# A change to a kernel

A Trainium2 kernel in raw Bass. Each change is traced through the code before it is run; then its result is given, and at the end why.

## The inputs

From the reference program:

~~~python
kernel_name = 'mk_adj_preln_d1_adj_r2_001c57'
_drawn_inputs = setup_inputs
def setup_inputs(seed: int=0):
    np.random.seed(seed)
    _w = jnp.asarray
    def _rec_inputs():
        import jax
        import jax.numpy as jnp
        _gk = jax.random.key(seed)
        x = 7.22e-05 + 1 * jax.random.normal(jax.random.fold_in(_gk, 1), (32, 256, 1024), jnp.float32)
        _a = jax.random.bernoulli(jax.random.fold_in(_gk, 2), 0.03125, (256, 256))
        _a = jnp.logical_or(_a, jnp.swapaxes(_a, -1, -2))
        _a = jnp.logical_or(_a, jnp.eye(256, dtype=bool))
        _af = _a.astype(jnp.float32)
        _af = _af * jax.random.uniform(jax.random.fold_in(_gk, 3), (256, 256), jnp.float32, 0.05, 0.0885215)
        adj = _af
        return (x, adj)
    x, adj = _rec_inputs()
    def _L0_gnn_setup():
        import jax, jax.numpy as jnp
        import numpy as np
        B, S, N = (8, 256, 1024)
        HID = 256
        K = 8
        def _construct_adj(x, k):
            Bn, Sn, Nn = x.shape
            fv = x.mean(axis=1)
            nf = fv / jnp.linalg.norm(fv, axis=1, keepdims=True)
            sim = nf[:, :, None] * nf[:, None, :]
            kk = min(k, Nn - 1)
            _, idx = jax.lax.top_k(sim, kk + 1)
            idx = idx[..., 1:]
            b_ix = jnp.arange(Bn)[:, None, None]
            r_ix = jnp.arange(Nn)[None, :, None]
            adj = jnp.zeros((Bn, Nn, Nn), x.dtype).at[b_ix, r_ix, idx].set(1.0)
            adj = jnp.maximum(adj, jnp.swapaxes(adj, 1, 2))
            d = jnp.arange(Nn)
            adj = adj.at[:, d, d].set(1.0)
            return adj
        def _gc(x, adj, W, b):
            deg = adj.sum(axis=2, keepdims=True)
            deg = jnp.where(deg == 0, jnp.ones_like(deg), deg)
            h = x @ W.T + b
            return jnp.einsum('bij,bjh->bih', adj / deg, h)
        key = jax.random.key(seed)
        k0, k1, k2 = jax.random.split(key, 3)
        x = jax.random.normal(k0, (B, S, N), jnp.float32)
        W1 = jax.random.normal(k1, (HID, S), jnp.float32) * 0.02
        b1 = jnp.zeros((HID,), jnp.float32)
        W2 = jax.random.normal(k2, (S, HID), jnp.float32) * 0.02
        b2 = jnp.zeros((S,), jnp.float32)
        return {'x': x, 'W1': W1, 'b1': b1, 'W2': W2, 'b2': b2}
    _L0_gnn_all = _L0_gnn_setup()
    _L0_gnn_in = {k: v for k, v in _L0_gnn_all.items() if k in ('b1', 'b2')}
    del _L0_gnn_all
    return {'x': x, 'adj': adj, 'L0_gnn_b1': _L0_gnn_in['b1'], 'L0_gnn_b2': _L0_gnn_in['b2']}
def setup_inputs(seed=0):
    import zlib
    import numpy as np
    out = dict(_drawn_inputs(seed))
    spreads = {'L0_gnn_b1': (0.0, 0.341), 'L0_gnn_b2': (0.0, 0.1)}
    factors = {}
    for name, (base, spread) in spreads.items():
        noise = np.random.default_rng([zlib.crc32(name.encode()), seed]).standard_normal(out[name].shape)
        drawn = base * np.exp(spread * noise) if base else spread * noise
        out[name] = jnp.asarray(drawn.astype(out[name].dtype))
    for name, factor in factors.items():
        out[name] = (out[name] * factor).astype(out[name].dtype)
    return out
~~~

## The kernel

This version passes the check below. Parts that the changes do not touch are left out, as marked.

~~~python
from contextlib import ExitStack
import numpy as np
import concourse.bass as bass
from concourse import mybir
F32 = mybir.dt.float32
F32R = mybir.dt.float32r
BF16 = mybir.dt.bfloat16
U32 = mybir.dt.uint32
ALU = mybir.AluOpType
ACT = mybir.ActivationFunctionType
AX_X = mybir.AxisListType.X
P = 128
KF = 2
S = KF * P
N = 1024
H = 512
G = 4
NX = 4
NR = 3
NH = 8
LEAD = 8
RB = 8
K_TOP = 8
NCLS = 8
NSRC = 9
T_MARK = -1e-30
M_MARK = -4.0
PAST = -5.0
BIG = -(2.0 ** 120)
C_COMMON, C_STATIC = 4, 6
D0 = float(K_TOP + 1)
def class_tables():
    bits = [(c & 1, 1 - (c >> 2), (c >> 1) & 1) for c in range(NCLS)]
    pick = np.array([[(1 - zc) * ms + zc * es for _, ms, es in bits] for zc, _, _ in bits], np.float32)
    adj = np.maximum(pick, pick.T)
    own = 1.0 - np.diag(adj)
    return adj, own
COLS = {}
def constants(n_groups):
# ... lines 40 to 43 left out
    base = np.zeros((P, n_groups))
    for k in range(n_groups):
        base[:, k] = (k * G + quad) * N + np.where((row >= 8) & (row < 16), row - 7, 0)
    parts = [
        ("cls", np.where(row < 16, row % 8, -1.0)[:, None]),
        ("less", np.where((row >= 8) & (row < 16), -1.0, 0.0)[:, None]),
        ("eps", np.full((P, 1), 1e-5)),
        ("adj", np.tile(adj.reshape(1, -1), (P, 1))),
        ("keep_own", np.tile(keep_own.reshape(1, -1), (P, 1))),
        ("own", np.tile(own[None], (P, 1))),
        ("adj_common", np.tile(adj[None, :, C_COMMON] * D0, (P, 1))),
        ("adj_static", np.tile(adj[None, :, C_STATIC], (P, 1))),
        ("pick_n", np.array([[float(p % 32 < NCLS and (p // 32) * NCLS + p % 32 == q) for q in range(G * NCLS)]
# ... lines 57 to 62 left out
    at = 0
# ... lines 64 to 70 left out
def build(nc, x, x_t, w_t, b1, b2, small, staged, out):
    NB = x.shape[0]
    LAST = NB - 1
    GROUPS = NB // G
    S_WID = small.shape[1]
    with ExitStack() as ctx:
        def sb(name, shape, dt=F32):
            return ctx.enter_context(nc.sbuf_tensor(name, shape, dt))
        def pb(name, shape, dt=F32):
            return ctx.enter_context(nc.psum_tensor(name, shape, dt))
        def sem(name):
            return ctx.enter_context(nc.semaphore(name))
        xin = sb("xin", [P, NX, KF, N])
        res = sb("res", [P, NR, KF, N])
        hb = sb("hb", [P, NH, KF, N])
# ... lines 86 to 90 left out
        fv = sb("fv", [P, N + 8])
# ... lines 92 to 95 left out
        w_hi = sb("w_hi", [P, KF, S], F32R)
# ... lines 97 to 99 left out
        bias1 = sb("bias1", [P, KF])
        bias2 = sb("bias2", [P, KF])
        stats = sb("stats", [P, 2, KF, 2, 6])
        mv = sb("mv", [P, 2, KF, 2])
        std = sb("std", [P, KF])
        unit = sb("unit", [P, 2])
        rstd = sb("rstd", [P, KF, RB])
        nmean = sb("nmean", [P, KF, RB])
        h_tot = sb("h_tot", [P, KF, RB])
        best = sb("best", [P, 8])
        dst = sb("dst", [P, G])
        first = sb("first", [P, 8])
        found = sb("found", [P, 8], U32)
# ... lines 113 to 125 left out
        src3 = sb("src3", [P, KF, 2 * NCLS])
        v_hi = sb("v_hi", [P, P], F32R)
        tab = sb("tab", [P, P], F32R)
        ps = [pb(f"ps{u}", [P, H]) for u in range(6)]
        aux = pb("aux", [P, 2 * H])
        V2 = aux[:, 0:P]
        STAT = aux[:, P:P + K_TOP]
        XT = aux[:, H:H + S].rearrange("p (k q e) -> p k q e", k=KF, q=G)
        X1 = aux[:, H + S:H + S + KF * G * NCLS].rearrange("p (m g c) -> p m g c", m=KF, g=G)
        at = H + S + KF * G * NCLS
        DEG = aux[:, at:at + G * NCLS].rearrange("p (g c) -> p g c", g=G)
        RDS = aux[:, at + 32:at + 32 + G]
        SUMS = aux[:, at + 40:at + 40 + KF * G * 3].rearrange("p (k s g) -> p k s g", k=KF, s=3)
        PICK = aux[:, at + 64:at + 64 + K_TOP]
        NBC = aux[:, 2 * H - G * NCLS:2 * H]
        def c_(name):
            a, b = COLS[name]
            return cst[:, a:b]
        def rows_of(b, m):
            a = 32 * ((b % G + 2 * m) % G)
            return slice(a, a + 2 * NCLS)
        def onehot_of(b, m, n):
            return onehot[rows_of(b, m), (b // G) % 2, m, n]
        def half_of(h):
            return slice(h * H, h * H + H)
        x_first = sem("x_first")
        x_loaded = [sem(f"x_loaded{i}") for i in range(NX)]
        res_loaded = [sem(f"res_loaded{i}") for i in range(NR)]
        stored = [sem(f"stored{i}") for i in range(NR)]
        small_loaded = sem("small_loaded")
        w_loaded = sem("w_loaded")
        mask_loaded = sem("mask_loaded")
        bias_loaded = sem("bias_loaded")
        whi_ready = sem("whi_ready")
# ... lines 160 to 162 left out
        std_ready = sem("std_ready")
# ... lines 164 to 166 left out
        fv_done = sem("fv_done")
        fv_copied = sem("fv_copied")
        static_ready = sem("static_ready")
        zero_ready = sem("zero_ready")
        code_ready = sem("code_ready")
# ... lines 172 to 209 left out
        def group_at(t, step):
            k = (t + 1) // G + 1
            return k if (t + 1) % G == step and 1 < k < GROUPS else None
        def nth(b, h):
            return 2 * b + h + 1
        def pair1(b, h):
            i = h if b == 0 else 2 - (4 * b - 1 + 2 * h) % 3
            return ps[2 * i:2 * i + 2]
        def pair2(b, h):
            i = 2 - (4 * b + 2 + 2 * h) % 3
            return ps[2 * i:2 * i + 2]
        @block.sync
        def _(sp):
            x_v = x.rearrange("b (k p) n -> b p k n", p=P)
            out_v = out.rearrange("b (k p) n -> b p k n", p=P)
            def load_x(b):
                if b >= NX:
                    sp.wait_ge(h_ready, b - NX + 1)
                sp.dma_start(xin[:, b % NX], x_v[b]).then_inc(x_loaded[b % NX], 16)
            def load_res(b):
                if b >= NR:
                    sp.wait_ge(stored[b % NR], 16 * (b // NR))
                sp.dma_start(res[:, b % NR], x_v[b]).then_inc(res_loaded[b % NR], 16)
            sp.dma_start(xin[:, 0, 0], x_v[0, :, 0]).then_inc(x_first, 16)
            sp.dma_start(xin[:, 0, 1], x_v[0, :, 1]).then_inc(x_loaded[0], 16)
            sp.dma_start(cst[:], small).then_inc(small_loaded, 16)
            load_x(1)
            sp.dma_start(w[:], w_t.rearrange("(k p) n -> p k n", p=P)).then_inc(w_loaded, 16)
            sp.dma_start(r[:, 0, 0:P], staged).then_inc(mask_loaded, 16)
            sp.dma_start(bias1[:], b1).then_inc(bias_loaded, 16)
            sp.dma_start(bias2[:], b2).then_inc(bias_loaded, 16)
            load_x(2)
            load_x(3)
            for b in range(NX, LEAD):
                load_x(b)
            for b in range(NR):
                load_res(b)
            for b in range(LEAD, LEAD + NX - 1):
                load_x(b)
            for t in range(NB):
                if t + LEAD + NX - 1 < NB:
                    load_x(t + LEAD + NX - 1)
                if t < LAST:
                    sp.wait_ge(out_ready, 4 * t + 4)
                    sp.dma_start(out_v[t], res[:, t % NR]).then_inc(stored[t % NR], 16)
                else:
                    for i in range(4):
                        n, m = half_of(i // 2), i % 2
                        sp.wait_ge(out_ready, 4 * t + i + 1)
                        sp.dma_start(out_v[t, :, m, n], res[:, t % NR, m, n]).then_inc(stored[t % NR], 16)
                if t + NR < NB:
                    load_res(t + NR)
            for i in range(NR):
                sp.wait_ge(stored[i], 16 * ((NB - 1 - i) // NR + 1) + (48 if i == LAST % NR else 0))
        @block.scalar
        def _(act):
            def root(b):
                act.wait_ge(stats_ready, b + 1)
                nc.scalar.activation(std[:], mv[:, b % 2, :, 1], ACT.Sqrt, bias=c_("eps")).then_inc(std_ready, 1)
            def normalise(b, kf):
                a, e = b % NH, b % RB
                if kf == 0:
                    act.wait_ge(norm_ready, b + 1)
                    if b >= NH:
                        act.wait_ge(hlo_ready, nth(b - NH, 1))
                last = nc.scalar.activation(
                    hb[:, a, kf], xin[:, b % NX, kf], ACT.Relu, bias=nmean[:, kf, e:e + 1],
                    scale=rstd[:, kf, e:e + 1], accum_out=h_tot[:, kf, e:e + 1])
                if kf == KF - 1:
                    last.then_inc(h_ready, 1)
                elif b == G - 1:
                    last.then_inc(h_part, 1)
            def take_sums(k):
                act.wait_ge(fv_done, k + 1)
                if k > 0:
                    act.wait_ge(code_ready, 3 * k)
                nc.scalar.activation(fv[:, 1:N], aux[:, 0:N - 1], ACT.Copy).then_inc(fv_copied, 1)
                nc.scalar.activation(fv[:, 0:1], aux[:, N - 1:N], ACT.Copy).then_inc(fv_copied, 1)
            def split_h(b, h):
                n = half_of(h)
                act.wait_ge(h_ready, b + 1)
                if b > 0:
                    act.wait_ge(h_used, nth(b - 1, h))
                nc.scalar.activation(h_hi[:, :, n], hb[:, b % NH, :, n], ACT.Copy).then_inc(hhi_ready, 1)
            def relu(b, h, m):
                k, g, e = b // G, b % G, b % RB
                gp = k % 2
                bank = pair1(b, h)
                if m == 0:
                    if h == 0:
                        act.wait_ge(beta_ready, k + 1)
                    if b > 0:
                        act.wait_ge(rlo_ready, nth(b - 1, h))
                act.wait_ge(l1_done, 2 * nth(b, h) - 1 + m)
                com = dict(bias=beta[:, gp, m, g, 0:1], scale=1.0 / (D0 * D0))
                if h == 0:
# ... lines 306 to 314 left out
            def first_unit():
                for m in range(KF):
                    relu(0, 0, m)
                    act.wait_ge(r_ready, m + 1)
                    nc.scalar.activation(r_hi[:, m, 0:H], r[:, m, 0:H], ACT.Copy).then_inc(
                        rhi_part if m == 0 else rhi_ready, 1)
            def split_r(b, h):
                n = half_of(h)
                act.wait_ge(r_ready, 2 * nth(b, h))
                if b > 0:
                    act.wait_ge(l2_done, 2 * nth(b - 1, h))
                nc.scalar.activation(r_hi[:, :, n], r[:, :, n], ACT.Copy).then_inc(rhi_ready, 1)
            act.wait_ge(unit_ready, 1)
            nc.scalar.activation(unit[:, 1:2], unit[:, 0:1], ACT.Sqrt)
            act.wait_ge(small_loaded, 16)
            for b in range(G):
                root(b)
                normalise(b, 0)
                normalise(b, 1)
                if b == 1:
                    act.wait_ge(w_loaded, 16)
                    nc.scalar.activation(w_hi[:], w[:], ACT.Copy).then_inc(whi_ready, 1)
            root(4)
            split_h(0, 0)
            split_h(0, 1)
            take_sums(0)
            normalise(4, 0)
            root(5)
            normalise(4, 1)
            split_h(1, 0)
            split_h(1, 1)
            normalise(5, 0)
# ... lines 347 to 388 left out
        def _(pool):
            def split_h(b, h):
                n = half_of(h)
                pool.wait_ge(hhi_ready, nth(b, h))
                for kf in range(KF):
                    last = nc.gpsimd.tensor_tensor(h_lo[:, kf, n], hb[:, b % NH, kf, n], h_hi[:, kf, n].bitcast(F32),
                                                   ALU.subtract)
                last.then_inc(hlo_ready, 1)
            def split_r(b, h):
                n = half_of(h)
                for kf in range(KF):
                    if b == 0 and h == 0 and kf == 0:
                        pool.wait_ge(rhi_part, 1)
                    else:
                        pool.wait_ge(rhi_ready, nth(b, h))
                    last = nc.gpsimd.tensor_tensor(r_lo[:, kf, n], r[:, kf, n], r_hi[:, kf, n].bitcast(F32),
                                                   ALU.subtract)
                last.then_inc(rlo_ready, 1)
            def gather(k):
                pool.wait_ge(rows_ready, k + 1)
                if k > 0:
                    pool.wait_ge(xt_done, k)
                nc.gpsimd.indirect_dma_start(
                    out=xg[:], out_offset=None, in_=x_t,
                    in_offset=bass.IndirectOffsetOnAxis(ap=rows[:, 0:1], axis=0)).then_inc(gathered, 16)
            def tables(k):
                gp = k % 2
                mx = mix[:, gp, :, :, 0:NCLS]
                shape = [P, G, NCLS, NCLS]
                pool.wait_ge(deg_ready, k + 1)
                pool.wait_ge(dst_ready, k + 1)
                nc.gpsimd.tensor_tensor(
                    mx[:, :, :, C_STATIC], c_("adj_static").unsqueeze(1).broadcast_to([P, G, NCLS]),
                    dst[:].unsqueeze(2).broadcast_to([P, G, NCLS]),
                    ALU.mult).then_inc(pool_group, 1)
                nc.gpsimd.tensor_copy(mx[:, :, :, C_COMMON],
                                      c_("adj_common").unsqueeze(1).broadcast_to([P, G, NCLS])).then_inc(pool_group, 1)
                pool.wait_ge(pool_group, 4 * k + 2)
                nc.gpsimd.tensor_tensor(
                    mx, mx, c_("keep_own").rearrange("p (c s) -> p c s", c=NCLS).unsqueeze(1).broadcast_to(shape),
                    ALU.add).then_inc(pool_group, 1)
                pool.wait_ge(pool_group, 4 * k + 3)
                nc.gpsimd.tensor_tensor(
                    mx, mx, rdeg[:, gp].unsqueeze(3).broadcast_to(shape), ALU.mult).then_inc(pool_group, 1)
                pool.wait_ge(pool_group, 4 * k + 4)
                nc.gpsimd.tensor_copy(mix[:, gp, :, :, NCLS], mix[:, gp, :, :, C_COMMON]).then_inc(mix_ready, 1)
            pool.wait_ge(mask_loaded, 16)
            nc.gpsimd.tensor_copy(mask[:], r[:, 0, 0:P]).then_inc(mask_ready, 1)
            pool.wait_ge(whi_ready, 1)
            nc.gpsimd.tensor_tensor(w_lo[:], w[:], w_hi[:].bitcast(F32), ALU.subtract).then_inc(wlo_ready, 1)
            split_h(0, 0)
            split_h(0, 1)
            split_h(1, 0)
            gather(0)
            split_h(1, 1)
            tables(0)
            def products(b):
                e, gp, g = b % RB, (b // G) % 2, b % G
                shape = [P, KF, NCLS, NSRC]
                pool.wait_ge(mix_ready, b // G + 1)
                pool.wait_ge(r_ready, 2 * nth(b, 1))
                if b > 0:
                    pool.wait_ge(src3_ready, b)
                nc.gpsimd.tensor_tensor(
                    prod[:], src2[:, :, e].unsqueeze(2).broadcast_to(shape),
                    mix[:, gp, g].unsqueeze(1).broadcast_to(shape), ALU.mult).then_inc(prod_ready, 1)
# ... lines 455 to 472 left out
        def _(pe):
            def first_sums():
                for q in range(G):
                    for kf in range(KF):
                        if q == G - 1 and kf == 0:
                            pe.wait_ge(h_part, 1)
                        else:
                            pe.wait_ge(h_ready, q + 1)
                        for h in range(2):
                            last = nc.tensor.matmul(
                                aux[32 * q:32 * q + 32, half_of(h)], c_("ones")[:, 0:32], hb[:, q, kf, half_of(h)],
                                start=(kf == 0), stop=(kf == KF - 1), tile_position=(0, 32 * q))
                last.then_inc(fv_done, 1)
            def column_sums(k):
                pe.wait_ge(h_ready, G * k + G)
                pe.wait_ge(beta_ready, k)
                for h in range(2):
                    n = half_of(h)
                    for kf in range(KF):
                        for q in range(G):
                            last = nc.tensor.matmul(
                                aux[32 * q:32 * q + 32, n], c_("ones")[:, 0:32], hb[:, (G * k + q) % NH, kf, n],
                                start=(kf == 0), stop=(kf == KF - 1), tile_position=(0, 32 * q))
                last.then_inc(fv_done, 1)
            def transposes(k):
                pe.wait_ge(gathered, 16 * (k + 1))
                pe.wait_ge(fv_copied, 2 * k + 2)
                for kf in range(KF):
                    last = nc.tensor.matmul(aux[:, H + kf * P:H + kf * P + P], xg[:, kf * P:kf * P + P], c_("ident"),
                                            start=True, stop=True, skip_group_check=True)
                last.then_inc(xt_done, 1)
            def spread_counts(k):
                pe.wait_ge(cntd_ready, k + 1)
                nc.tensor.matmul(NBC, c_("ones"), cnt_d[:], start=True, stop=True,
                                 skip_group_check=True).then_inc(cnt_done, 1)
            def class_values(k):
                pe.wait_ge(src1_ready, k + 1)
                for m in range(KF):
                    for kf in range(KF):
                        last = nc.tensor.matmul(X1[:, m].rearrange("p g c -> p (g c)"), w[:, kf, m * P:m * P + P],
                                                src1[:, kf].rearrange("p g c -> p (g c)"),
                                                start=(kf == 0), stop=(kf == KF - 1), skip_group_check=True)
                last.then_inc(x1_done, 1)
            def product_hi(bank, mov, n, rest=None):
                for kf in range(KF):
                    for m in range(KF):
                        if kf == 0 and m == 1 and rest is not None:
                            pe.wait_ge(rest, 1)
                        for wt in (w_hi, w_lo):
                            nc.tensor.matmul(bank[m][:], wt[:, kf, m * P:m * P + P], mov[:, kf, n],
                                             start=(kf == 0 and wt is w_hi), stop=False, skip_group_check=True)
            def product_lo(bank, mov, n):
                for kf in range(KF):
                    for m in range(KF):
                        last = nc.tensor.matmul(bank[m][:], w_hi[:, kf, m * P:m * P + P], mov[:, kf, n],
                                                start=False, stop=False, skip_group_check=True)
                return last
            def layer1(b, h, between=None):
                n = half_of(h)
                bank = pair1(b, h)
                pe.wait_ge(hhi_ready, nth(b, h))
                if b > 1 and h == 0:
                    pe.wait_ge(out_ready, 2 * nth(b - 2, 1))
                elif b > 0 and h == 1:
                    pe.wait_ge(out_ready, 2 * nth(b - 1, 0))
                product_hi(bank, h_hi, n)
                if between is not None:
                    between()
                pe.wait_ge(hlo_ready, nth(b, h))
                product_lo(bank, h_lo, n).then_inc(h_used, 1)
            def masks(b, h):
                pe.wait_ge(onehot_ready, b // G + 1)
                for m in range(KF):
                    q = rows_of(b, m)
                    nc.tensor.matmul(pair1(b, h)[m][:], mask[q, :], onehot_of(b, m, half_of(h)), start=False, stop=True,
                                     tile_position=(q.start, 0), skip_group_check=True).then_inc(l1_done, 1)
            def add_terms(b, h):
                pe.wait_ge(tab_ready, b + 1)
                for m in range(KF):
                    q = rows_of(b, m)
                    nc.tensor.matmul(pair2(b, h)[m][:], tab[q, :], onehot_of(b, m, half_of(h)), start=False, stop=True,
                                     tile_position=(q.start, 0), skip_group_check=True).then_inc(l2_done, 1)
            def layer2(b, h, between=None):
                n = half_of(h)
                bank = pair2(b, h)
                if b == 0 and h == 0:
                    pe.wait_ge(rhi_part, 1)
                    product_hi(bank, r_hi, n, rhi_ready)
                else:
                    pe.wait_ge(rhi_ready, nth(b, h))
                    product_hi(bank, r_hi, n)
                if between is not None:
                    between()
                pe.wait_ge(rlo_ready, nth(b, h))
                product_lo(bank, r_lo, n)
            def class_terms(b):
                pe.wait_ge(src3_ready, b + 1)
                k = min(b // G + 1, GROUPS - 1) if b > 0 else 0
                pe.wait_ge(fv_copied, 2 * k + 2)
                pe.wait_ge(static_ready, k + 1)
                for kf in range(KF):
                    for m in range(KF):
                        q = rows_of(b, m)
                        last = nc.tensor.matmul(
                            V2[q], src3[:, kf], w[:, kf, m * P:m * P + P],
                            start=(kf == 0), stop=(kf == KF - 1), tile_position=(0, q.start), skip_group_check=True)
                last.then_inc(v2_done, 1)
            def first_counts():
                transposes(1)
                spread_counts(1)
            pe.wait_ge(small_loaded, 16)
            first_sums()
            pe.wait_ge(wlo_ready, 1)
            layer1(0, 0)
            layer1(0, 1)
            layer1(1, 0)
            transposes(0)
            spread_counts(0)
            class_values(0)
            pe.wait_ge(mask_ready, 1)
            masks(0, 0)
            masks(0, 1)
            masks(1, 0)
            layer2(0, 0)
            for t in range(LAST):
                def terms():
                    if t > 0 and (t + 1) % G == 0:
                        class_values((t + 1) // G)
                    class_terms(t)
                if t > 0:
                    layer1(t + 1, 0, terms)
                    masks(t + 1, 0)
                else:
                    terms()
                add_terms(t, 0)
                if group_at(t, 0) is not None:
                    column_sums(group_at(t, 0))
                layer2(t, 1)
                if group_at(t, 2) is not None:
                    transposes(group_at(t, 2))
                    spread_counts(group_at(t, 2))
                if t == 2:
                    layer1(t + 1, 1, first_counts)
                else:
                    layer1(t + 1, 1)
                masks(t + 1, 1)
                add_terms(t, 1)
                if t == 0:
                    column_sums(1)
                layer2(t + 1, 0)
            class_terms(LAST)
            layer2(LAST, 1, lambda: add_terms(LAST, 0))
            add_terms(LAST, 1)
        @block.vector
        def _(dve):
            def spreads(b, kf):
                a = b % NX
                if b == 0 and kf == 0:
                    dve.wait_ge(x_first, 16)
                else:
                    dve.wait_ge(x_loaded[a], 16 * (b // NX + 1))
                for h in range(2):
                    last = nc.vector.bn_stats(stats[:, b % 2, kf, h], xin[:, a, kf, half_of(h)])
                if kf == KF - 1:
                    last.then_inc(dve_stats, 1)
            def join(b):
                dve.wait_ge(dve_stats, b + 1)
                for kf in range(KF):
                    last = nc.vector.bn_aggr(mv[:, b % 2, kf], stats[:, b % 2, kf].rearrange("p a b -> p (a b)"))
                last.then_inc(stats_ready, 1)
            def moments(b):
                spreads(b, 0)
                spreads(b, 1)
                join(b)
            def scales(b):
                e = b % RB
                dve.wait_ge(std_ready, b + 1)
                nc.vector.reciprocal(rstd[:, :, e], std[:]).then_inc(dve_rstd, 1)
                dve.wait_ge(dve_rstd, b + 1)
                for kf in range(KF):
                    last = nc.vector.tensor_scalar(nmean[:, kf, e:e + 1], rstd[:, kf, e:e + 1], mv[:, b % 2, kf, 0:1], -1.0,
                                                   ALU.mult, ALU.mult)
                last.then_inc(norm_ready, 1)
            def top_first(k):
                nc.vector.memset(fv[:, N:], PAST)
                dve.wait_ge(fv_copied, 2 * k + 2)
                nc.vector.max(best[:], fv[:, 0:N]).then_inc(dve_top, 1)
                nc.vector.tensor_scalar(STAT, fv[:, 1:K_TOP + 1], 0.0, 6.0, ALU.is_equal, ALU.add).then_inc(static_ready, 1)
                nc.vector.tensor_scalar(code[:], fv[:, 0:N], 0.0, 4.0, ALU.is_equal, ALU.add).then_inc(zero_ready, 1)
            def top_next(k):
                dve.wait_ge(dve_top, 5 * k + 1)
                nc.vector.tensor_copy(first[:, 0:1], best[:, 0:1]).then_inc(dve_top, 1)
                dve.wait_ge(dve_top, 5 * k + 2)
                nc.vector.match_replace(fv[:], first[:], fv[:], T_MARK).then_inc(dve_top, 1)
            def top_best(k):
                dve.wait_ge(dve_top, 5 * k + 3)
                nc.vector.max(best[:], fv[:, 0:N]).then_inc(dve_top, 1)
            def top_rows(k):
                dve.wait_ge(dve_top, 5 * k + 4)
                nc.vector.max_index(found[:], best[:], fv[:, 0:N]).then_inc(dve_pick, 1)
                dve.wait_ge(dve_pick, 4 * k + 1)
                nc.vector.tensor_copy(PICK, found[:]).then_inc(dve_pick, 1)
                dve.wait_ge(dve_pick, 4 * k + 2)
                nc.vector.tensor_tensor(picked[:], PICK, c_("pick_k"), ALU.mult).then_inc(dve_pick, 1)
                dve.wait_ge(dve_pick, 4 * k + 3)
                nc.vector.tensor_reduce(node[:], picked[:], AX_X, ALU.add).then_inc(dve_pick, 1)
                if k > 0:
                    dve.wait_ge(gathered, 16 * k)
                dve.wait_ge(dve_pick, 4 * k + 4)
                nc.vector.tensor_scalar(rows[:], node[:], c_("base")[:, k:k + 1], None, ALU.add).then_inc(rows_ready, 1)
            def top_mark(k):
                nc.vector.match_replace(fv[:, 0:N], best[:], fv[:, 0:N], M_MARK).then_inc(dve_top, 1)
            def codes(k):
                dve.wait_ge(static_ready, k + 1)
                dve.wait_ge(zero_ready, k + 1)
                dve.wait_ge(dve_top, 5 * k + 5)
                nc.vector.scalar_tensor_tensor(code_r[:, K_TOP:N - 1], fv[:, K_TOP + 1:N], 0.0, code[:, K_TOP + 1:N],
                                               ALU.min, ALU.add).then_inc(code_ready, 1)
                nc.vector.scalar_tensor_tensor(code_r[:, 0:K_TOP], fv[:, 1:K_TOP + 1], 0.0, STAT, ALU.min,
                                               ALU.add).then_inc(code_ready, 1)
                nc.vector.scalar_tensor_tensor(code_r[:, N - 1:N], fv[:, 0:1], 0.0, code[:, 0:1], ALU.min,
                                               ALU.add).then_inc(code_ready, 1)
            def group_onehot(k):
                dve.wait_ge(code_ready, 3 * k + 3)
                nc.vector.tensor_scalar(onehot[:, k % 2, 0], code_r[:], c_("cls"), None, ALU.is_equal, ALU.add,
                                        accum_out=cnt[:]).then_inc(counted, 1)
            def group_counts(k):
                dve.wait_ge(counted, k + 1)
                nc.vector.tensor_scalar(cnt_d[:], c_("pick_n"), cnt[:], None, ALU.mult).then_inc(cntd_ready, 1)
            def group_twin(k, i):
                q = slice(64 * i, 64 * i + 64)
                o = slice(64 - 64 * i, 128 - 64 * i)
                last = nc.vector.tensor_scalar(onehot[o, k % 2, 1], code_r[q], c_("cls")[q], None, ALU.is_equal)
                if i == 1:
                    last.then_inc(onehot_ready, 1)
            def group_degrees(k):
                gp = k % 2
                e = slice(G * gp, G * gp + G)
                shape = [P, G, NCLS, NCLS]
                mx = mix[:, gp, :, :, 0:NCLS]
                dve.wait_ge(cnt_done, k + 1)
                nc.vector.tensor_tensor(
                    mx, c_("adj").rearrange("p (c s) -> p c s", c=NCLS).unsqueeze(1).broadcast_to(shape),
                    NBC.rearrange("p (g c) -> p g c", g=G).unsqueeze(2).broadcast_to(shape),
                    ALU.mult).then_inc(dve_deg, 1)
                dve.wait_ge(dve_deg, 4 * k + 1)
                nc.vector.tensor_reduce(DEG, mx, AX_X, ALU.add).then_inc(dve_deg, 1)
                nc.vector.tensor_copy(SUMS[:, :, 0], h_tot[:, :, e])
                dve.wait_ge(dve_deg, 4 * k + 2)
                nc.vector.tensor_tensor(DEG, DEG, c_("own").unsqueeze(1).broadcast_to([P, G, NCLS]),
                                        ALU.add).then_inc(dve_deg, 1)
                dve.wait_ge(dve_deg, 4 * k + 3)
                nc.vector.reciprocal(rdeg[:, gp], DEG).then_inc(deg_ready, 1)
            def group_factors(k):
                gp = k % 2
                nc.vector.tensor_copy(dst[:], DEG[:, :, C_STATIC]).then_inc(dst_ready, 1)
                nc.vector.reciprocal(RDS, DEG[:, :, C_STATIC]).then_inc(dve_deg, 1)
                dve.wait_ge(dve_deg, 4 * k + 4)
                dve.wait_ge(deg_ready, k + 1)
                nc.vector.tensor_tensor(rdeg2[:, gp], RDS, rdeg[:, gp, :, C_STATIC], ALU.mult)
            def group_gathered(k):
                e = slice(G * (k % 2), G * (k % 2) + G)
                shape = [P, KF, G, 16]
                hg = XT[:, :, :, 0:16]
                dve.wait_ge(xt_done, k + 1)
                nc.vector.tensor_tensor(hg, hg, rstd[:, :, e].unsqueeze(3).broadcast_to(shape),
                                        ALU.mult).then_inc(dve_gnorm, 1)
                dve.wait_ge(dve_gnorm, 4 * k + 1)
                nc.vector.tensor_tensor(hg, hg, nmean[:, :, e].unsqueeze(3).broadcast_to(shape),
                                        ALU.add).then_inc(dve_gnorm, 1)
                dve.wait_ge(dve_gnorm, 4 * k + 2)
                nc.vector.tensor_scalar(hg, hg, 0.0, None, ALU.max).then_inc(dve_gnorm, 1)
                dve.wait_ge(dve_gnorm, 4 * k + 3)
                for s in range(2):
                    last = nc.vector.tensor_reduce(SUMS[:, :, 1 + s], hg[:, :, :, 8 * s:8 * s + 8], AX_X, ALU.add)
                last.then_inc(dve_gnorm, 1)
            def group_sources(k):
                gp = k % 2
                dve.wait_ge(dve_gnorm, 4 * k + 4)
                for c, s in ((slice(0, 4), 0), (slice(4, 8, 2), 1), (slice(5, 8, 2), 2)):
                    n = len(range(*c.indices(NCLS)))
                    last = nc.vector.tensor_tensor(
                        src1[:, :, :, c], rdeg[:, gp, :, c].unsqueeze(1).broadcast_to([P, KF, G, n]),
                        SUMS[:, :, s].unsqueeze(3).broadcast_to([P, KF, G, n]), ALU.mult)
                last.then_inc(src1_ready, 1)
            def group_biases(k):
                gp = k % 2
                e = slice(G * gp, G * gp + G)
                dve.wait_ge(x1_done, k + 1)
                if k == 0:
                    dve.wait_ge(bias_loaded, 32)
                nc.vector.tensor_tensor(
                    X1.rearrange("p m g c -> p m (g c)"), X1.rearrange("p m g c -> p m (g c)"),
                    bias1[:].unsqueeze(2).broadcast_to([P, KF, G * NCLS]), ALU.add).then_inc(dve_pre, 1)
                dve.wait_ge(dve_pre, k + 1)
                nc.vector.tensor_scalar(src2[:, :, e, 0:NCLS], X1, 0.0, None, ALU.max)
                nc.vector.tensor_tensor(
                    beta[:, gp], X1[:, :, :, C_COMMON:NCLS:2],
                    rdeg[:, gp, :, C_COMMON:NCLS:2].unsqueeze(1).broadcast_to([P, KF, G, 2]),
                    ALU.mult).then_inc(beta_ready, 1)
            def class_terms(b):
                dve.wait_ge(prod_ready, b + 1)
                nc.vector.tensor_reduce(
                    src3[:].rearrange("p k (d c) -> p k d c", d=2),
                    prod[:].unsqueeze(2).broadcast_to([P, KF, 2, NCLS, NSRC]), AX_X, ALU.add).then_inc(src3_ready, 1)
            def table(b):
                dve.wait_ge(v2_done, b + 1)
                nc.vector.tensor_copy(v_hi[:], V2).then_inc(vhi_ready, 1)
                dve.wait_ge(vhi_ready, b + 1)
                nc.vector.scalar_tensor_tensor(tab[:], v_hi[:].bitcast(F32), c_("less"), V2,
                                               ALU.mult, ALU.add).then_inc(tab_ready, 1)
            def finish(b, h):
                n = half_of(h)
                bank = pair2(b, h)
                if h == 0:
                    dve.wait_ge(res_loaded[b % NR], 16 * (b // NR + 1))
                for m in range(KF):
                    dve.wait_ge(l2_done, 2 * nth(b, h) - 1 + m)
                    nc.vector.scalar_tensor_tensor(res[:, b % NR, m, n], bank[m][:], bias2[:, m:m + 1],
                                                   res[:, b % NR, m, n], ALU.add, ALU.add).then_inc(out_ready, 1)
            nc.vector.memset(unit[:, 0:1], 1.0).then_inc(unit_ready, 1)
            nc.vector.memset(first[:], PAST)
            moments(0)
            scales(0)
            dve.wait_ge(small_loaded, 16)
            for b in range(1, G):
                moments(b)
                scales(b)
            moments(4)
            scales(4)
            moments(5)
            top_first(0)
            top_next(0)
            top_best(0)
            top_rows(0)
            top_mark(0)
            codes(0)
            group_onehot(0)
            group_counts(0)
            scales(5)
            group_degrees(0)
# ... lines 814 to 854 left out
            table(2)
            finish(2, 0)
            codes(1)
            group_onehot(1)
            group_counts(1)
            group_twin(1, 0)
            scales(11)
            group_degrees(1)
            group_factors(1)
            finish(2, 1)
            group_gathered(1)
            group_sources(1)
            group_twin(1, 1)
            class_terms(3)
            for t in range(3, NB):
                ahead = t + LEAD + 1
                if group_at(t, 0) is not None or t == LAST - G:
                    group_biases((t + 1) // G)
                table(t)
                finish(t, 0)
                if group_at(t, 1) is not None:
                    codes(group_at(t, 1))
                if group_at(t, 2) is not None:
                    group_counts(group_at(t, 2))
                if ahead < NB:
                    moments(ahead)
# ... lines 881 to 906 left out
def kernel(x, adj, L0_gnn_b1, L0_gnn_b2):
# ... lines 908 to 921 left out
    ins = [nc.dram_tensor(name, a.shape, F32, kind="ExternalInput").ap() for name, a in arrays.items()]
    out = nc.dram_tensor("out", arrays["x"].shape, F32, kind="ExternalOutput").ap()
# ... lines 924 to 927 left out
~~~

## The check

Each version is built for the chip and then run in the instruction-level simulator with its race detector on. The run must end, and the outputs must be finite and agree with the reference within bounds. A version can fail by a data race, a semaphore race, a deadlock, NaN or inf, wrong values, a read of memory that it has not written, or a refusal by the build. The simulator fills memory that was never written with NaN and refuses most reads of bytes that still belong to an earlier tile.

## Change 1, to the kernel above

~~~diff
--- before.py
+++ after.py
@@ -47,7 +47,6 @@
     parts = [
         ("cls", np.where(row < 16, row % 8, -1.0)[:, None]),
         ("less", np.where((row >= 8) & (row < 16), -1.0, 0.0)[:, None]),
-        ("eps", np.full((P, 1), 1e-5)),
         ("adj", np.tile(adj.reshape(1, -1), (P, 1))),
         ("keep_own", np.tile(keep_own.reshape(1, -1), (P, 1))),
         ("own", np.tile(own[None], (P, 1))),
@@ -103,6 +102,7 @@
         mv = sb("mv", [P, 2, KF, 2])
         std = sb("std", [P, KF])
         unit = sb("unit", [P, 2])
+        eps = sb("eps", [P, 1])
         rstd = sb("rstd", [P, KF, RB])
         nmean = sb("nmean", [P, KF, RB])
         h_tot = sb("h_tot", [P, KF, RB])
@@ -148,7 +148,7 @@
             return onehot[rows_of(b, m), (b // G) % 2, m, n]
         def half_of(h):
             return slice(h * H, h * H + H)
-        x_first = sem("x_first")
+        x_first = [sem(f"x_first{i}") for i in range(2)]
         x_loaded = [sem(f"x_loaded{i}") for i in range(NX)]
         res_loaded = [sem(f"res_loaded{i}") for i in range(NR)]
         stored = [sem(f"stored{i}") for i in range(NR)]
@@ -230,16 +230,16 @@
                 if b >= NR:
                     sp.wait_ge(stored[b % NR], 16 * (b // NR))
                 sp.dma_start(res[:, b % NR], x_v[b]).then_inc(res_loaded[b % NR], 16)
-            sp.dma_start(xin[:, 0, 0], x_v[0, :, 0]).then_inc(x_first, 16)
-            sp.dma_start(xin[:, 0, 1], x_v[0, :, 1]).then_inc(x_loaded[0], 16)
+            for b in range(2):
+                sp.dma_start(xin[:, b, 0], x_v[b, :, 0]).then_inc(x_first[b], 16)
+                sp.dma_start(xin[:, b, 1], x_v[b, :, 1]).then_inc(x_loaded[b], 16)
             sp.dma_start(cst[:], small).then_inc(small_loaded, 16)
-            load_x(1)
+            load_x(2)
             sp.dma_start(w[:], w_t.rearrange("(k p) n -> p k n", p=P)).then_inc(w_loaded, 16)
+            load_x(3)
             sp.dma_start(r[:, 0, 0:P], staged).then_inc(mask_loaded, 16)
             sp.dma_start(bias1[:], b1).then_inc(bias_loaded, 16)
             sp.dma_start(bias2[:], b2).then_inc(bias_loaded, 16)
-            load_x(2)
-            load_x(3)
             for b in range(NX, LEAD):
                 load_x(b)
             for b in range(NR):
@@ -265,7 +265,7 @@
         def _(act):
             def root(b):
                 act.wait_ge(stats_ready, b + 1)
-                nc.scalar.activation(std[:], mv[:, b % 2, :, 1], ACT.Sqrt, bias=c_("eps")).then_inc(std_ready, 1)
+                nc.scalar.activation(std[:], mv[:, b % 2, :, 1], ACT.Sqrt, bias=eps[:]).then_inc(std_ready, 1)
             def normalise(b, kf):
                 a, e = b % NH, b % RB
                 if kf == 0:
@@ -280,10 +280,12 @@
                 elif b == G - 1:
                     last.then_inc(h_part, 1)
             def take_sums(k):
-                act.wait_ge(fv_done, k + 1)
+                act.wait_ge(fv_done, 2 * k + 1)
                 if k > 0:
                     act.wait_ge(code_ready, 3 * k)
-                nc.scalar.activation(fv[:, 1:N], aux[:, 0:N - 1], ACT.Copy).then_inc(fv_copied, 1)
+                nc.scalar.activation(fv[:, 1:H + 1], aux[:, 0:H], ACT.Copy).then_inc(fv_copied, 1)
+                act.wait_ge(fv_done, 2 * k + 2)
+                nc.scalar.activation(fv[:, H + 1:N], aux[:, H:N - 1], ACT.Copy).then_inc(fv_copied, 1)
                 nc.scalar.activation(fv[:, 0:1], aux[:, N - 1:N], ACT.Copy).then_inc(fv_copied, 1)
             def split_h(b, h):
                 n = half_of(h)
@@ -326,18 +328,14 @@
                 nc.scalar.activation(r_hi[:, :, n], r[:, :, n], ACT.Copy).then_inc(rhi_ready, 1)
             act.wait_ge(unit_ready, 1)
             nc.scalar.activation(unit[:, 1:2], unit[:, 0:1], ACT.Sqrt)
-            act.wait_ge(small_loaded, 16)
             for b in range(G):
                 root(b)
                 normalise(b, 0)
                 normalise(b, 1)
-                if b == 1:
-                    act.wait_ge(w_loaded, 16)
-                    nc.scalar.activation(w_hi[:], w[:], ACT.Copy).then_inc(whi_ready, 1)
             root(4)
             split_h(0, 0)
+            take_sums(0)
             split_h(0, 1)
-            take_sums(0)
             normalise(4, 0)
             root(5)
             normalise(4, 1)
@@ -432,6 +430,8 @@
                     mx, mx, rdeg[:, gp].unsqueeze(3).broadcast_to(shape), ALU.mult).then_inc(pool_group, 1)
                 pool.wait_ge(pool_group, 4 * k + 4)
                 nc.gpsimd.tensor_copy(mix[:, gp, :, :, NCLS], mix[:, gp, :, :, C_COMMON]).then_inc(mix_ready, 1)
+            pool.wait_ge(w_loaded, 16)
+            nc.gpsimd.tensor_copy(w_hi[:], w[:]).then_inc(whi_ready, 1)
             pool.wait_ge(mask_loaded, 16)
             nc.gpsimd.tensor_copy(mask[:], r[:, 0, 0:P]).then_inc(mask_ready, 1)
             pool.wait_ge(whi_ready, 1)
@@ -440,8 +440,8 @@
             split_h(0, 1)
             split_h(1, 0)
             gather(0)
+            tables(0)
             split_h(1, 1)
-            tables(0)
             def products(b):
                 e, gp, g = b % RB, (b // G) % 2, b % G
                 shape = [P, KF, NCLS, NSRC]
@@ -482,7 +482,8 @@
                             last = nc.tensor.matmul(
                                 aux[32 * q:32 * q + 32, half_of(h)], c_("ones")[:, 0:32], hb[:, q, kf, half_of(h)],
                                 start=(kf == 0), stop=(kf == KF - 1), tile_position=(0, 32 * q))
-                last.then_inc(fv_done, 1)
+                            if q == G - 1 and kf == KF - 1:
+                                last.then_inc(fv_done, 1)
             def column_sums(k):
                 pe.wait_ge(h_ready, G * k + G)
                 pe.wait_ge(beta_ready, k)
@@ -493,10 +494,10 @@
                             last = nc.tensor.matmul(
                                 aux[32 * q:32 * q + 32, n], c_("ones")[:, 0:32], hb[:, (G * k + q) % NH, kf, n],
                                 start=(kf == 0), stop=(kf == KF - 1), tile_position=(0, 32 * q))
-                last.then_inc(fv_done, 1)
+                    last.then_inc(fv_done, 1)
             def transposes(k):
                 pe.wait_ge(gathered, 16 * (k + 1))
-                pe.wait_ge(fv_copied, 2 * k + 2)
+                pe.wait_ge(fv_copied, 3 * k + 3)
                 for kf in range(KF):
                     last = nc.tensor.matmul(aux[:, H + kf * P:H + kf * P + P], xg[:, kf * P:kf * P + P], c_("ident"),
                                             start=True, stop=True, skip_group_check=True)
@@ -568,7 +569,7 @@
             def class_terms(b):
                 pe.wait_ge(src3_ready, b + 1)
                 k = min(b // G + 1, GROUPS - 1) if b > 0 else 0
-                pe.wait_ge(fv_copied, 2 * k + 2)
+                pe.wait_ge(fv_copied, 3 * k + 3)
                 pe.wait_ge(static_ready, k + 1)
                 for kf in range(KF):
                     for m in range(KF):
@@ -577,30 +578,41 @@
                             V2[q], src3[:, kf], w[:, kf, m * P:m * P + P],
                             start=(kf == 0), stop=(kf == KF - 1), tile_position=(0, q.start), skip_group_check=True)
                 last.then_inc(v2_done, 1)
+            def idle_products(count, n):
+                for _ in range(count):
+                    nc.tensor.matmul(aux[:, 0:n], w[:, 0, 0:P], hb[:, 0, 0, 0:n], start=True, stop=True,
+                                     skip_group_check=True)
             def first_counts():
                 transposes(1)
                 spread_counts(1)
             pe.wait_ge(small_loaded, 16)
             first_sums()
             pe.wait_ge(wlo_ready, 1)
+            pe.wait_ge(w_loaded, 16)
             layer1(0, 0)
             layer1(0, 1)
             layer1(1, 0)
+            pe.wait_ge(fv_copied, 3)
+            idle_products(6, H)
             transposes(0)
             spread_counts(0)
+            idle_products(4, H)
             class_values(0)
             pe.wait_ge(mask_ready, 1)
             masks(0, 0)
             masks(0, 1)
             masks(1, 0)
+            idle_products(2, H // 2)
             layer2(0, 0)
             for t in range(LAST):
                 def terms():
-                    if t > 0 and (t + 1) % G == 0:
+                    if t > 3 and (t + 1) % G == 0:
                         class_values((t + 1) // G)
                     class_terms(t)
                 if t > 0:
                     layer1(t + 1, 0, terms)
+                    if t == 3:
+                        class_values(1)
                     masks(t + 1, 0)
                 else:
                     terms()
@@ -611,15 +623,12 @@
                 if group_at(t, 2) is not None:
                     transposes(group_at(t, 2))
                     spread_counts(group_at(t, 2))
-                if t == 2:
-                    layer1(t + 1, 1, first_counts)
-                else:
-                    layer1(t + 1, 1)
+                layer1(t + 1, 1)
                 masks(t + 1, 1)
                 add_terms(t, 1)
                 if t == 0:
                     column_sums(1)
-                layer2(t + 1, 0)
+                layer2(t + 1, 0, first_counts if t == 2 else None)
             class_terms(LAST)
             layer2(LAST, 1, lambda: add_terms(LAST, 0))
             add_terms(LAST, 1)
@@ -627,8 +636,8 @@
         def _(dve):
             def spreads(b, kf):
                 a = b % NX
-                if b == 0 and kf == 0:
-                    dve.wait_ge(x_first, 16)
+                if b < 2 and kf == 0:
+                    dve.wait_ge(x_first[b], 16)
                 else:
                     dve.wait_ge(x_loaded[a], 16 * (b // NX + 1))
                 for h in range(2):
@@ -655,7 +664,7 @@
                 last.then_inc(norm_ready, 1)
             def top_first(k):
                 nc.vector.memset(fv[:, N:], PAST)
-                dve.wait_ge(fv_copied, 2 * k + 2)
+                dve.wait_ge(fv_copied, 3 * k + 3)
                 nc.vector.max(best[:], fv[:, 0:N]).then_inc(dve_top, 1)
                 nc.vector.tensor_scalar(STAT, fv[:, 1:K_TOP + 1], 0.0, 6.0, ALU.is_equal, ALU.add).then_inc(static_ready, 1)
                 nc.vector.tensor_scalar(code[:], fv[:, 0:N], 0.0, 4.0, ALU.is_equal, ALU.add).then_inc(zero_ready, 1)
@@ -790,20 +799,21 @@
                     dve.wait_ge(l2_done, 2 * nth(b, h) - 1 + m)
                     nc.vector.scalar_tensor_tensor(res[:, b % NR, m, n], bank[m][:], bias2[:, m:m + 1],
                                                    res[:, b % NR, m, n], ALU.add, ALU.add).then_inc(out_ready, 1)
+            nc.vector.memset(eps[:], 1e-5)
             nc.vector.memset(unit[:, 0:1], 1.0).then_inc(unit_ready, 1)
             nc.vector.memset(first[:], PAST)
-            moments(0)
-            scales(0)
-            dve.wait_ge(small_loaded, 16)
-            for b in range(1, G):
+            for b in range(G):
                 moments(b)
                 scales(b)
             moments(4)
+            spreads(5, 0)
             scales(4)
-            moments(5)
+            spreads(5, 1)
+            join(5)
             top_first(0)
             top_next(0)
             top_best(0)
+            dve.wait_ge(small_loaded, 16)
             top_rows(0)
             top_mark(0)
             codes(0)
@@ -858,19 +868,21 @@
             group_onehot(1)
             group_counts(1)
             group_twin(1, 0)
+            group_twin(1, 1)
             scales(11)
+            finish(2, 1)
             group_degrees(1)
             group_factors(1)
-            finish(2, 1)
+            class_terms(3)
             group_gathered(1)
             group_sources(1)
-            group_twin(1, 1)
-            class_terms(3)
             for t in range(3, NB):
                 ahead = t + LEAD + 1
-                if group_at(t, 0) is not None or t == LAST - G:
+                if t > 3 and (t + 1) % G == 0 and t < LAST:
                     group_biases((t + 1) // G)
                 table(t)
+                if t == 3:
+                    group_biases(1)
                 finish(t, 0)
                 if group_at(t, 1) is not None:
                     codes(group_at(t, 1))
~~~

### Trace

1. Hunks in order.
- `eps` leaves the constant table; an SBUF tensor `eps` [P,1] is added.
- `x_first` becomes two semaphores. Blocks 0 and 1 load in halves, and the load order shifts.
- `root` takes `bias=eps[:]`.
- `take_sums` makes three copies: `fv_done` counts 2 per group and `fv_copied` 3.
- ACT drops its `small_loaded` wait and its `w_hi` copy; `take_sums(0)` moves ahead of `split_h(0, 1)`.
- Pool makes `w_hi`; `tables(0)` precedes `split_h(1, 1)`.
- `first_sums` and `column_sums` increment `fv_done` per half; the waits become `3 * k + 3`.
- `idle_products` is added on `aux[:, 0:n]`, reading `w` and `hb[:, 0, 0]`, with three calls.
- `class_values(1)` and `first_counts` move.
- DVE: `eps` memset, later `small_loaded` wait, `spreads(5, ·)` split, and `finish(2, 1)`, `group_twin(1, 1)`, `class_terms(3)` and `group_biases(1)` moved.

2. Does anything write `eps` before ACT reads it? `nc.vector.memset(eps[:], 1e-5)` is the first DVE instruction and carries no increment. `root(0)` waits `stats_ready` 1, incremented by a later DVE `bn_aggr`. The Trainium skill calls the VectorE queue strict FIFO, so that increment comes after the memset. The bias is a [P,1] SBUF operand of fp32, a legal pointer operand. Any other use of `c_("eps")` would be in a left-out line; the printed code has none left.

3. Loads. For b=1, kf=0 the wait is `x_first[1]` 16; for kf=1 it is `x_loaded[1]` 16, met only by the second-half DMA. `load_x(5)` adds the next 16 only after `h_ready` 2, which follows `normalise(1)`, itself behind that wait. For b=5 the wait is 32. `load_x(2)` and `load_x(3)` each occur once. The counts hold.

4. The removed `small_loaded` on ACT: its printed instructions now read no `cst`. On DVE, the calls before the new wait (`moments`, `scales`, `top_first`, `top_next`, `top_best`) use no `c_`. `top_rows` is the first to use `c_("pick_k")`, after the wait. Closed.

5. `fv_done` counting. In `first_sums` the increments fall at q=3, kf=1, h=0 and h=1, giving 2. Every h=0 matmul is issued before the first of them, and matmuls complete in program order. In `column_sums(k)` the increment sits inside the h loop, giving 2 per group, so the waits `2 * k + 1` and `2 * k + 2` fit k=0, k=1 and k=7. The first copy reads `aux[:, 0:512]`, one 2 KiB bank, while PE may still be writing `aux[:, 512:1024]`, the other bank. Copies write `fv` 1..512, 513..1023 and 0, which covers all 1024 columns. `fv_copied` reaches 3 after group 0 and 6 after group 1, as the waits expect.

6. Pool makes `w_hi` after `w_loaded`; `w_lo` waits `whi_ready`, and PE waits `wlo_ready` before `layer1(0, 0)`. Both operands are in SBUF. PE also waits `w_loaded` 16, which covers `w` itself.

7. Could `tables(0)` before `split_h(1, 1)` block? `tables(0)` waits `deg_ready`, which needs `cnt_done` 1 from `spread_counts(0)`. PE reaches that after `layer1(1, 0)`, needing `hlo_ready` 3, which Pool gives through `split_h(1, 0)` first. `layer1(1, 1)` comes later in PE order. No cycle here.

8. `idle_products(6, H)`: does it touch live PSUM? It issues `nc.tensor.matmul(aux[:, 0:n], ...)` with n=512, so it writes columns 0..511 on all 128 partitions. The layout has `V2 = aux[:, 0:P]` at columns 0..127 and `STAT = aux[:, P:P + K_TOP]` at columns 128..135. STAT lies inside the write.

9. Who uses STAT then? DVE `top_first(0)` waits `fv_copied` 3, issues `max`, then writes STAT with `tensor_scalar(STAT, fv[:, 1:K_TOP + 1], ...)`, incrementing `static_ready`. `codes(0)` later reads STAT as `in1` of its second `scalar_tensor_tensor`, the source of `code_r[:, 0:K_TOP]`.

10. What orders PE against those? Before the six matmuls PE waits `pe.wait_ge(fv_copied, 3)`. That is the same condition as the DVE wait, and it orders PE only behind the ACT copies. PE's latest waits before that one are those of the three `layer1` units: `hhi_ready` 3 and `hlo_ready` 3. `hlo_ready` 3 comes from Pool `split_h(1, 0)`, which waits on ACT `split_h(1, 0)`. That follows `root(5)` on ACT, with `stats_ready` 6, given by `join(5)`. In DVE order `join(5)` stands before `top_first(0)`. So PE knows DVE only up to `join(5)`, and the STAT write may fall before, during or after the matmuls.

11. Is there an edge in the opposite direction, from the matmuls to DVE? After `fv_copied` 3, DVE waits before `codes(0)` are its own `dve_top`, `dve_pick`, `static_ready`, `zero_ready` and `small_loaded`. None comes from PE. The first PE signal afterwards is `cnt_done`, in `group_degrees(0)`, after `codes(0)` has read STAT. So neither direction is ordered, for the write and for the read.

12. Does a DVE order come through `transposes(0)`? It waits `gathered` 16, which needs `rows_ready`; but the six matmuls are issued before it, so that wait does not hold them. A matmul landing after the STAT write replaces 6 or 7 with a product. The Trainium skill also says two engines on one bank and quadrant at once raise a collision, even at disjoint columns; here the columns are the same.

13. `idle_products(4, H)` comes after `spread_counts(0)`, which waits `cntd_ready` 1. That follows `counted` and `code_ready` 3, so the STAT read is done. Those four, and the two of n=256, are ordered against group 0's STAT. Group 1's STAT write waits `fv_copied` 6, behind `column_sums(1)`.

14. The idle matmuls also read `hb[:, 0, 0, 0:n]`. `normalise(8, 0)` overwrites slot 0 after `hlo_ready` 2 and `norm_ready` 9. Where it is issued is left out, so this stays open.

15. Remaining moves. `group_biases` ran for k=1 and for t=3..23 (k=2..7 by `group_at`, calling index 1..6) plus t=27; now it runs at t=3 for 1 and at t=7..27 for 2..7, the same set. At t=3, DVE runs `table(3)` first, then waits `x1_done` 2. PE gives `class_terms(3)` inside `layer1(4, 0)` and `class_values(1)` after it. `layer1(4, 0)` needs `out_ready` 12, from `finish(2, 1)`, already issued on DVE. `first_counts` in `layer2(3, 0)` follows `add_terms(2, 1)`, so `finish(2, 1)` before `group_degrees(1)` is not blocked. No cycle appears.

16. The counts, loads and moves close, while the first idle batch writes STAT's columns with no order against DVE's write or read of them. The lack of an edge holds on every schedule, whichever access lands first; wrong values are only a possible consequence. The forecast is a data race on the `aux` bank between PE and DVE.

Verdict before the run: it fails with a data race (chance of passing: 4 in 100).

### Result

The version failed with a data race.

~~~text
PsumBankConflict: PSUM bank conflict (core 0): PE WRITE(aux) and the earlier DVE WRITE(aux) both use PSUM bank 6, partitions 0-31, and nothing orders them: the earlier instruction is DVE instruction #57 and engine PE is only synchronized with DVE instructions through #54.
Prior Instruction I-4792 : DVE TensorScalarPtr out=[dt.float32@aux_set+128:[[1024, 128], [1, 8]]] in=[dt.float32@fv_set+1:[[1032, 128], [1, 8]], 0, 6] op0=AluOpType.is_equal reverse0=False op1=AluOpType.add reverse1=False apply_transpose=False is_tensor_scalar_addr=False is_scalar_tensor_tensor=False is_tensor_tensor_scan=False negate_second_output=False  update:S[static_ready]++1
Current Instruction I-2058 :  PE Matmult wait:S[fv_copied]>=3 out=[dt.float32@aux_set:[[1024, 128], [1, 512]]] in=[dt.float32@hb_set:[[16384, 128], [1, 512]], dt.float32@w_set:[[512, 128], [1, 128]]] start_tensor_calc=True stop_tensor_calc=True tile_size=(128, 128) tile_position=(0, 0) 
~~~

## Trying a fix

Steps 10 and 11 found it: DVE #57 is `top_first(0)`'s STAT write; PE's `fv_copied` wait knows DVE only through #54. The first idle batch needs an edge covering STAT's last read in `codes(0)`. `code_ready` 3 supplies it; moving to bank 7 would meet PICK.

~~~diff
--- before.py
+++ after.py
@@ -594,4 +594,5 @@
             layer1(1, 0)
             pe.wait_ge(fv_copied, 3)
+            pe.wait_ge(code_ready, 3)
             idle_products(6, H)
             transposes(0)
~~~

`code_ready` 3 follows both the STAT write and its read, so bank 6 is free for the six matmuls. `codes(0)` waits on no later PE signal, so no cycle arises, and group 1 increments `code_ready` only after `column_sums(1)`. The main risk is step 14's open read of `hb` slot 0: a left-out `normalise(8, 0)` may overwrite it before the last idle batch is ordered. Chance of passing: 72 in 100.

The patched version passed the check.

The pass confirms that waiting for `codes(0)` orders the first idle batch; the patched version was not run on a chip. The patch cures the fault and gives up the batch's overlap with the DVE work up to `codes(0)`. A count of 2 would already cover STAT's read. One correction: in "PE's `fv_copied` wait knows DVE only through #54", that knowledge comes from ACT's `split_h(1, 0)`, behind `join(5)`, which PE's wait for `hhi_ready` 3 gives and `hlo_ready` 3 gives again. The `hb` risk, a guess at left-out lines, drew no report.

## Why change 1 failed

A wait on the event that releases two engines orders neither against the other: PE and DVE both go on from ACT's copies. Before the change, PE's next write to STAT's bank after the group 0 sums was V2 in `class_terms(0)`. Its `static_ready` wait covered the STAT write, and its `src3_ready` wait, which comes from DVE work behind `codes(0)`, covered the read.

A chip would be exposed as well: the Trainium skill's PSUM page says the hardware does not arbitrate two engines on one bank and quadrant, raises `PSUM_COLLISION`, and mostly drops a colliding VectorE write. A matmul landing between the STAT write and `codes(0)` would also replace the codes. Not run.

The trace in hindsight. The forecast was right, and its cause is the reported one. Steps 8 to 11 decided it and hold. The message reports the unordered write pair; the unordered read by `codes(0)` is sound but not reported.

Step 15's set of `group_biases` calls stands on a recount: index 1 at t = 3, 2 to 6 at t = 7 to 23 and 7 at t = 27, before and after the change. The "k=1" named beside t = 3 is that same call.

Step 14 rested on left-out lines; the patched version's run raises no report there. The other moves that the trace closed ran in that version without a report too, though none was tested alone.

To carry over. When filler matmuls are added on a PSUM bank, list every tile with columns in that bank and check that each access to it by another engine on the filler's quadrants is ordered before or after the filler. A wait on an event that also releases that access is not such an order.
